# A change to a kernel

A Trainium2 kernel in Tile for eight cores. Each change is traced through the code before it is run; then its result is given, and at the end why.

## The inputs

From the reference program:

~~~python
kernel_name = 'mk_adaln_d1_jaxref_r8_571bf2'
~~~

The reference program's inputs, by name, type and shape, before any split over the cores:

~~~text
L0_attn_X: bfloat16 [4, 256, 256]
L0_attn_W_in: bfloat16 [768, 256]
L0_attn_b_in: bfloat16 [768]
L0_attn_W_out: bfloat16 [256, 256]
L0_attn_b_out: bfloat16 [256]
L0_ffn_router_w: bfloat16 [8, 256]
L0_ffn_Wg: bfloat16 [8, 704, 256]
L0_ffn_Wu: bfloat16 [8, 704, 256]
L0_ffn_Wd: bfloat16 [8, 256, 704]
L0_c: bfloat16 [4, 256]
L0_wmod: bfloat16 [256, 1536]
~~~

## The kernel

This version passes the check below.

~~~python
import numpy as np
import concourse.bass as bass
from concourse import mybir
from concourse.replica_groups import get_cc_xor_peer_info
BF = mybir.dt.bfloat16
FH = mybir.dt.float16
F32 = mybir.dt.float32
ACTF = mybir.ActivationFunctionType
ALU = mybir.AluOpType
AX = ("core_a", "core_b")
def input_shard_spec():
    return {
        "L0_attn_X": (AX, None, None),
        "L0_c": (AX, None),
        "L0_ffn_Wg": ("hbm", None, None),
        "L0_ffn_Wu": ("hbm", None, None),
        "L0_ffn_Wd": ("hbm", None, None),
    }
def _tables():
    inv = 1.0 / 10000.0 ** (np.arange(0, 128, 2, dtype=np.float64) / 128.0)
    fr = np.repeat(np.arange(256, dtype=np.float64)[:, None] * inv[None, :], 2, axis=1)
    sign = np.tile([-1.0, 1.0], 64)[None, :]
    cos, sin = np.cos(fr), np.sin(fr) * sign
    tok = lambda t: t.reshape(2, 128, 128).transpose(1, 0, 2).reshape(128, 256)
    cat = np.concatenate([np.eye(128), tok(cos), tok(sin), cos.T, sin.T], axis=1)
    return cat.astype(np.float16)
def kernel(tc, ins, outs):
    nc = tc.nc
    out = outs[0]
    X, C = ins["L0_attn_X"], ins["L0_c"]
    W_in, b_in = ins["L0_attn_W_in"], ins["L0_attn_b_in"]
    W_out, b_out = ins["L0_attn_W_out"], ins["L0_attn_b_out"]
    RW, Wg, Wu, Wd, WM = (ins["L0_ffn_router_w"], ins["L0_ffn_Wg"], ins["L0_ffn_Wu"],
                          ins["L0_ffn_Wd"], ins["L0_wmod"])
    V, S, G, T = nc.vector, nc.scalar, nc.gpsimd, nc.tensor
    tables = nc.inline_tensor(_tables(), name="const_tables")
    ET = mybir.EngineType
    with (
        tc.sbuf_pool(name="sb", bufs=1) as sb,
        tc.sbuf_pool(name="wk", bufs=3) as wk,
        tc.psum_pool(name="ps", bufs=8) as psp,
        tc.manual_schedule(engines={ET.PE, ET.Activation, ET.DVE, ET.Pool, ET.SP}),
    ):
        def ps(shape, dt=F32, name="ps"):
            return psp.tile(shape, dt, name=name, tag="ps")
        def swap(ap):
            return bass.AP(ap.tensor, ap.offset + 1, [*list(ap.ap)[:-1], [2, ap.shape[-1] // 2], [-1, 2]])
        x = sb.tile([128, 2, 256], BF, name="x")
        nc.sync.dma_start(out=x[:], in_=X[0].rearrange("(a p) d -> p a d", p=128))
        ccol = sb.tile([128, 2], BF, name="ccol")
        bocol = sb.tile([128, 2], BF, name="bocol")
        brow = sb.tile([1, 768], BF, name="brow")
        rw = sb.tile([8, 256], BF, name="rw")
        with nc.allow_non_contiguous_dma(reason="256 element vectors"):
            G.dma_start(out=ccol[:], in_=C[0].rearrange("(k p) -> p k", p=128))
            G.dma_start(out=bocol[:], in_=b_out[:].rearrange("(k p) -> p k", p=128))
        nc.sync.dma_start(out=brow[:], in_=b_in[:].rearrange("(o n) -> o n", o=1))
        tab = sb.tile([128, 1152], FH, name="tab")
        nc.sync.dma_start(out=tab[:, 0:128], in_=tables[:, 0:128])
        wmA = sb.tile([128, 2, 768], BF, name="wmA")
        wmB = sb.tile([128, 2, 768], BF, name="wmB")
        WMr = WM.rearrange("(k p) n -> p k n", p=128)
        nc.sync.dma_start(out=wmA[:], in_=WMr[:, :, 0:768])
        winT = sb.tile([128, 2, 768], BF, name="winT")
        nc.sync.dma_start(out=winT[:], in_=W_in[:, :], transpose=True)
        warm_in = sb.tile([1, 1], F32, name="warm_in")
        V.memset(warm_in[:], 0.0)
        warm_out = sb.tile([1, 1], F32, name="warm_out")
        S.activation(warm_out[:], warm_in[:], ACTF.Silu)
        nc.sync.dma_start(out=tab[:, 128:1152], in_=tables[:, 128:1152])
        woutT = sb.tile([128, 2, 256], BF, name="woutT")
        nc.sync.dma_start(out=woutT[:], in_=W_out[:, :], transpose=True)
        nc.sync.dma_start(out=wmB[:], in_=WMr[:, :, 768:1536])
        wgT, wuT, wdT = [], [], []
        for p in range(2):
            for (lst, W, nm) in ((wgT, Wg, "wg"), (wuT, Wu, "wu")):
                t = sb.tile([128, 2, 1408], BF, name=f"{nm}T{p}")
                nc.sync.dma_start(out=t[:], in_=W[2 * p:2 * p + 2].rearrange("e f d -> (e f) d"),
                                  transpose=True)
                lst.append(t)
            for q in range(2):
                e = 2 * p + q
                t = sb.tile([128, 6, 256], BF, name=f"wdT{e}")
                src = Wd[e]
                src = bass.AP(src.tensor, src.offset - 64 * q, [[704, 256], [1, 768]])
                nc.sync.dma_start(out=t[:], in_=src, transpose=True)
                wdT.append(t)
        ident = tab[:, 0:128]
        ones = sb.tile([128, 128], FH, name="ones")
        V.memset(ones[:], 1.0)
        onesr = sb.tile([1, 256], FH, name="onesr")
        V.memset(onesr[:], 1.0)
        mhalf = sb.tile([128, 2], F32, name="mhalf")
        V.memset(mhalf[:], -0.5)
        recvs = [sb.tile([128, 8, n], F32, name=f"recv{i}") for i, n in enumerate((128, 64, 64))]
        recv = [r[:].bitcast(BF) for r in recvs]
        V.memset(recvs[0][:], 0.0)
        two = lambda t: t.rearrange("p (i two) -> p i two", two=2)
        junk_ps = ps([128, 512], name="junk_ps")
        def warm(n, cols=512):
            for _ in range(n):
                T.matmul(junk_ps[:, 0:cols], ones[:],
                         ones[:].unsqueeze(1).to_broadcast([128, cols // 128, 128]), start=True, stop=True)
        warm(8)
        k_ps = [ps([128, 256], name=f"kps{a}") for a in range(2)]
        v_ps = ps([128, 2, 256], name="vps")
        q1_ps = ps([128, 2, 256], name="q1")
        q2_ps = ps([128, 256], name="q2")
        sf = sb.tile([128, 2], F32, name="sf")
        S.activation(sf[:], ccol[:], ACTF.Silu)
        shl = sb.tile([128, 2, 2], FH, name="shl")
        S.copy(shl[:, :, 0], sf[:])
        st1 = sb.tile([128, 2, 6], F32, name="st1")
        mv1 = sb.tile([128, 2, 2], F32, name="mv1")
        rs1 = sb.tile([128, 2], F32, name="rs1")
        xh = sb.tile([128, 2, 256], FH, name="xh")
        for a in range(2):
            V.bn_stats(st1[:, a], x[:, a])
        for a in range(2):
            V.bn_aggr(mv1[:, a], st1[:, a])
        V.tensor_scalar(rs1[:], mv1[:, :, 1], 1e-5, None, ALU.add)
        G.tensor_tensor(rs1[:], rs1[:], mhalf[:], ALU.pow)
        for a in range(2):
            V.tensor_scalar(xh[:, a], x[:, a], mv1[:, a, 0:1], None, ALU.subtract)
        V.tensor_tensor(shl[:, :, 1], sf[:], shl[:, :, 0], ALU.subtract)
        drs = sb.tile([128, 2, 128], FH, name="drs")
        for a in range(2):
            V.tensor_scalar(drs[:, a], ident, rs1[:, a:a + 1], None, ALU.mult)
        bqs = sb.tile([1, 128], BF, name="bqs")
        G.tensor_copy(two(bqs[:]), swap(brow[:, 0:128]))
        pid = G.partition_id()
        G.dma_start(out=rw[0:4], in_=RW[bass.ds((pid % 2) * 4, 4), :])
        G.dma_start(out=rw[4:8], in_=RW[bass.ds(4 - (pid % 2) * 4, 4), :])
        wqs = sb.tile([128, 2, 128], BF, name="wqs")
        for k in range(2):
            G.tensor_copy(two(wqs[:, k]), swap(winT[:, k, 0:128]))
        misc = ps([128, 512], name="misc")
        def mod_cols(w, c0):
            T.matmul(misc[:, c0 + 2:c0 + 4], onesr[:, 0:128], onesr[:, 0:2], start=True, stop=False)
            for j in range(6):
                for k in range(2):
                    for h in range(2 if j > 3 else 1):
                        T.matmul(misc[:, c0 + j:c0 + j + 1], w[:, k, j * 128:(j + 1) * 128], shl[:, k, h:h + 1],
                                 start=False, stop=(j == 5 and k + h == 2))
        def clamp_steps(src, name):
            mag = sb.tile([128, 2], F32, name=name + "mag")
            sg = sb.tile([128, 2], F32, name=name + "sg")
            sn = sb.tile([128, 2], F32, name=name + "sn")
            V.tensor_scalar(mag[:], src, 0.25, None, ALU.max)
            V.tensor_scalar(sg[:], src, -1.0, 0.25, ALU.mult, ALU.max)
            V.tensor_scalar(sn[:], src, 0.0, 2.0, ALU.is_ge, ALU.mult)
            yield mag
            V.tensor_tensor(mag[:], mag[:], sg[:], ALU.max)
            yield mag
            V.scalar_tensor_tensor(mag[:], sn[:], -1.0, mag[:], ALU.add, ALU.mult)
            yield mag
        mod_cols(wmA, 0)
        mc1 = sb.tile([128, 6], F32, name="mc1")
        S.copy(mc1[:], misc[:, 0:6])
        trs = [ps([128, 256], name=f"tr1{k}") for k in range(2)]
        for a in range(2):
            for k in range(2):
                T.matmul(trs[k][:, a * 128:(a + 1) * 128], xh[:, a, k * 128:(k + 1) * 128], drs[:, a],
                         start=True, stop=True)
        for a in range(2):
            T.matmul(k_ps[a][:], onesr[:, 0:128], brow[:, 256:512], start=True, stop=False)
        for a in range(2):
            T.matmul(v_ps[:, a], onesr[:, 0:128], brow[:, 512:768], start=(a == 0), stop=False)
        hT = sb.tile([128, 2, 256], FH, name="hT")
        for a in range(2):
            sl = slice(a * 128, (a + 1) * 128)
            V.tensor_scalar(hT[:, 0, sl], trs[0][:, sl], mc1[:, 2:3], mc1[:, 0:1], ALU.mult, ALU.add)
            S.activation(hT[:, 1, sl], trs[1][:, sl], ACTF.Identity, bias=mc1[:, 1:2], scale=mc1[:, 3:4])
        for a in range(2):
            for k in range(2):
                T.matmul(k_ps[a][:], hT[:, k, a * 128:(a + 1) * 128], winT[:, k, 256:512],
                         start=False, stop=(k == 1))
        for a in range(2):
            for k in range(2):
                T.matmul(v_ps[:, a], hT[:, k, a * 128:(a + 1) * 128], winT[:, k, 512:768],
                         start=False, stop=(a + k == 2))
        T.matmul(q1_ps[:, 0], brow[:, 0:128], onesr[:], start=True, stop=False)
        T.matmul(q1_ps[:, 1], bqs[:], onesr[:], start=False, stop=False)
        for k in range(2):
            T.matmul(q1_ps[:, 0], winT[:, k, 0:128], hT[:, k], start=False, stop=False)
            T.matmul(q1_ps[:, 1], wqs[:, k], hT[:, k], start=False, stop=(k == 1))
        T.matmul(q2_ps[:], brow[:, 128:256], onesr[:], start=True, stop=False)
        for k in range(2):
            T.matmul(q2_ps[:], winT[:, k, 128:256], hT[:, k], start=False, stop=(k == 1))
        ga_steps = clamp_steps(mc1[:, 4:6], "ga")
        ga = next(ga_steps)
        gabo = sb.tile([128, 2], F32, name="gabo")
        dg = sb.tile([128, 2, 128], FH, name="dg")
        dgb = sb.tile([128, 2, 128], FH, name="dgb")
        n2 = sb.tile([128, 2], F32, name="n2")
        junk = sb.tile([128, 2, 256], FH, name="junk")
        prod = sb.tile([128, 2, 256], FH, name="prod")
        t1 = sb.tile([128, 2, 128], FH, name="t1")
        t2 = sb.tile([128, 2, 128], FH, name="t2")
        kt = sb.tile([128, 2, 256], FH, name="kt")
        vt = sb.tile([128, 2, 256], FH, name="vt")
        cosK = tab[:, 128:384].rearrange("p (a d) -> p a d", a=2)
        sinK = tab[:, 384:640].rearrange("p (a i two) -> p a i two", a=2, two=2)
        V.tensor_copy(kt[:, 0], k_ps[0][:])
        S.activation(junk[:, 0], kt[:, 0], ACTF.Square, accum_out=n2[:, 0:1])
        next(ga_steps)
        V.tensor_copy(kt[:, 1], k_ps[1][:])
        S.activation(junk[:, 1], kt[:, 1], ACTF.Square, accum_out=n2[:, 1:2])
        next(ga_steps)
        S.copy(vt[:], v_ps[:])
        V.tensor_tensor(t1[:], kt[:, :, 0:128], cosK, ALU.mult)
        G.tensor_tensor(gabo[:], ga[:], bocol[:], ALU.mult)
        V.tensor_tensor(t2[:].rearrange("p a (i two) -> p a i two", two=2), swap(kt[:, :, 0:128]), sinK, ALU.mult)
        rnf = sb.tile([128, 2], F32, name="rnf")
        V.tensor_scalar(rnf[:], n2[:], 1e-24, None, ALU.max)
        G.tensor_tensor(rnf[:], rnf[:], mhalf[:], ALU.pow)
        V.tensor_tensor(kt[:, :, 0:128], t1[:], t2[:], ALU.add)
        for k in range(2):
            V.tensor_scalar(dg[:, k], ident, ga[:, k:k + 1], None, ALU.mult)
        for k in range(2):
            G.tensor_scalar(dgb[:, k], ident, gabo[:, k:k + 1], None, ALU.mult)
        q2 = sb.tile([128, 256], FH, name="q2s")
        qs = sb.tile([128, 2, 256], FH, name="qs")
        S.copy(qs[:], q1_ps[:])
        T.matmul(misc[:, 256:512], ones[:], dg[:].rearrange("p k d -> p (k d)"), start=True, stop=True)
        x2s = [ps([128, 256], name=f"x2{a}") for a in range(2)]
        for a in range(2):
            T.matmul(x2s[a][:], ident, x[:, a], start=True, stop=False)
            for k in range(2):
                T.matmul(x2s[a][:, k * 128:(k + 1) * 128], hT[:, k, a * 128:(a + 1) * 128], dg[:, k],
                         start=False, stop=False)
        grow = sb.tile([128, 256], FH, name="grow")
        S.copy(grow[:], misc[:, 256:512])
        S.copy(q2[:], q2_ps[:])
        V.tensor_tensor(prod[:], kt[:], vt[:], ALU.mult)
        rn = sb.tile([128, 2, 2], BF, name="rn")
        V.tensor_copy(rn[:, 0], rnf[:])
        V.tensor_tensor(qs[:, 0], qs[:, 0], tab[:, 640:896], ALU.mult)
        V.tensor_tensor(rn[:, 1], rnf[:], rn[:, 0], ALU.subtract)
        wog = sb.tile([128, 2, 256], FH, name="wog")
        V.tensor_tensor(wog[:], woutT[:], grow[:].unsqueeze(1).to_broadcast([128, 2, 256]), ALU.mult)
        V.tensor_tensor(qs[:, 1], qs[:, 1], tab[:, 896:1152], ALU.mult)
        A_ps = junk_ps[:, 0:2]
        for h in range(2):
            for d in range(2):
                for a in range(2):
                    T.matmul(A_ps[:, d:d + 1], prod[:, a, d * 128:(d + 1) * 128], rn[:, h, a:a + 1],
                             start=(d + h + a == 0), stop=(d + h + a == 3))
        for a in range(2):
            T.matmul(x2s[a][:], ones[:], dgb[:].rearrange("p k d -> p (k d)"), start=False, stop=False)
        wa = sb.tile([128, 2, 256], FH, name="wa")
        for k in (1, 0):
            V.tensor_scalar(wa[:, k], wog[:, k], A_ps[:, k:k + 1], None, ALU.mult)
        for a in range(2):
            T.matmul(x2s[a][:], q2[:, a * 128:(a + 1) * 128], wa[:, 1], start=False, stop=False)
        for a in range(2):
            for h in range(2):
                T.matmul(x2s[a][:], qs[:, h, a * 128:(a + 1) * 128], wa[:, 0], start=False, stop=(h == 1))
        mod_cols(wmB, 8)
        mc2 = sb.tile([128, 6], F32, name="mc2")
        for k in range(2):
            T.matmul(misc[:, 32 + 8 * k:40 + 8 * k], rw[:, k * 128:(k + 1) * 128], tab[0:8, 0:8],
                     start=(k == 0), stop=(k == 1))
        st2 = sb.tile([128, 2, 6], F32, name="st2")
        mv2 = sb.tile([128, 2, 2], F32, name="mv2")
        rs2 = sb.tile([128, 2], F32, name="rs2")
        nm2 = sb.tile([128, 2], F32, name="nm2")
        xc = sb.tile([128, 2, 256], FH, name="xc")
        drs2 = sb.tile([128, 2, 128], FH, name="drs2")
        for a in range(2):
            V.bn_stats(st2[:, a], x2s[a][:])
            V.bn_aggr(mv2[:, a], st2[:, a])
            V.tensor_scalar(rs2[:, a:a + 1], mv2[:, a, 1:2], 1e-5, None, ALU.add)
            V.tensor_scalar(nm2[:, a:a + 1], mv2[:, a, 0:1], -1.0, None, ALU.mult)
            G.tensor_tensor(rs2[:, a:a + 1], rs2[:, a:a + 1], mhalf[:, 0:1], ALU.pow)
            S.activation(xc[:, a], x2s[a][:], ACTF.Identity, bias=nm2[:, a:a + 1])
            if a == 0:
                S.copy(mc2[:], misc[:, 8:14])
        rT = sb.tile([128, 2, 8], BF, name="rT_s")
        S.copy(rT[:], misc[:, 32:48].rearrange("p (k e) -> p k e", k=2))
        dgB = sb.tile([128, 2, 128], FH, name="dgB")
        gbr = sb.tile([128, 256], FH, name="gbr_s")
        h2T = sb.tile([128, 2, 256], FH, name="h2T")
        warm(5)
        def transpose_tokens(a):
            tr2 = [ps([128, 128], name=f"tr2{a}{k}") for k in range(2)]
            for k in range(2):
                T.matmul(tr2[k][:], xc[:, a, k * 128:(k + 1) * 128], drs2[:, a], start=True, stop=True)
            return tr2
        def h2_tokens(a, tr2):
            sl = slice(a * 128, (a + 1) * 128)
            S.activation(h2T[:, 0, sl], tr2[0][:], ACTF.Identity, bias=mc2[:, 0:1], scale=mc2[:, 2:3])
            V.tensor_scalar(h2T[:, 1, sl], tr2[1][:], mc2[:, 3:4], mc2[:, 1:2], ALU.mult, ALU.add)
        gb_steps = clamp_steps(mc2[:, 4:6], "gb")
        gb = next(gb_steps)
        next(gb_steps)
        V.tensor_scalar(drs2[:, 0], ident, rs2[:, 0:1], None, ALU.mult)
        tr2a = transpose_tokens(0)
        next(gb_steps)
        for k in range(2):
            V.tensor_scalar(dgB[:, k], ident, gb[:, k:k + 1], None, ALU.mult)
        T.matmul(junk_ps[:, 0:256], ones[:], dgB[:].rearrange("p k d -> p (k d)"), start=True, stop=True)
        h2_tokens(0, tr2a)
        S.copy(gbr[:], junk_ps[:, 0:256])
        V.tensor_scalar(drs2[:, 1], ident, rs2[:, 1:2], None, ALU.mult)
        x2h = sb.tile([128, 2, 256], F32, name="x2h")
        def second_tokens():
            h2_tokens(1, transpose_tokens(1))
        crow = sb.tile([128, 6, 256], FH, name="crow")
        acts = {}
        def slot(j):
            return 3 * (j // 11) + (j % 11 > 4) + (j % 11 > 5)
        def weigh(t, g):
            tiles, toks = g
            w_ = toks.stop - toks.start
            i = 0
            while i < len(tiles):
                s0, n = slot(tiles[i]), 1
                step = slot(tiles[i + 1]) - s0 if i + 1 < len(tiles) else 0
                while i + n < len(tiles) and slot(tiles[i + n]) == s0 + n * step:
                    n += 1
                c = (crow[:, s0:s0 + n, toks] if step else
                     crow[:, s0, toks].unsqueeze(1).to_broadcast([128, n, w_]))
                r = t[:, i * w_:(i + n) * w_].rearrange("p (n w) -> p n w", n=n)
                V.tensor_tensor(r, r, c, ALU.mult)
                i += n
        def gate_up(g, between=None, weighed=True, after_sg=None, last=False):
            tiles, toks = g
            w_ = (toks.stop - toks.start)
            n = len(tiles)
            gp = ps([128, 512], name="gp")
            up = ps([128, 512], name="up")
            for (dst, w) in ((gp, wgT), (up, wuT)):
                if dst is up and between:
                    between()
                for i, j in enumerate(tiles):
                    t, jj = w[j // 11], j % 11
                    for k in range(2):
                        T.matmul(dst[:, i * w_:(i + 1) * w_], t[:, k, jj * 128:(jj + 1) * 128], h2T[:, k, toks],
                                 start=(k == 0), stop=(k == 1))
            sg = wk.tile([128, 512], BF, name="sg")
            S.activation(sg[:, 0:n * w_], gp[:, 0:n * w_], ACTF.Silu)
            if after_sg:
                after_sg()
            if weighed:
                weigh(sg, g)
            acts[g] = sg, up
            if not last:
                times_up(g)
        def times_up(g):
            sg, up = acts[g]
            n = len(g[0]) * (g[1].stop - g[1].start)
            acts[g] = at = wk.tile([128, 512], BF, name="at")
            V.tensor_tensor(at[:, 0:n], sg[:, 0:n], up[:, 0:n], ALU.mult)
        y = [sb.tile([128, 256], BF, name="y0")] + [sb.tile([128, 128], BF, name=f"y1{h}") for h in range(2)]
        ffn0 = sb.tile([128, 256], F32, name="ffn0")
        accs = {}
        done = {0: 0, 1: 0}
        def down(g):
            tiles, toks = g
            w_ = (toks.stop - toks.start)
            at = acts.pop(g)
            for a in range(toks.start // 128, toks.stop // 128):
                parts = (slice(0, 256),) if a == 0 else (slice(0, 128), slice(128, 256))
                for h, cols in enumerate(parts):
                    if (a, h) not in accs:
                        accs[a, h] = ps([128, 512], name=f"acc{a}{h}")
                    dst = accs[a, h][:, 0:cols.stop - cols.start]
                    for i, j in enumerate(tiles):
                        p, jj = j // 11, j % 11
                        w = wdT[2 * p][:, jj, cols] if jj < 6 else wdT[2 * p + 1][:, jj - 5, cols]
                        c0 = i * w_ + a * 128 - toks.start
                        T.matmul(dst, at[:, c0:c0 + 128], w, start=(done[a] + i == 0), stop=(done[a] + i == 21))
                    if done[a] + len(tiles) == 22:
                        if a == 0:
                            S.copy(ffn0[:], dst)
                            G.tensor_tensor(y[0][:], ffn0[:], x2h[:, 0], ALU.add)
                        else:
                            V.tensor_tensor(y[1 + h][:], dst, x2h[:, 1, cols], ALU.add)
                done[a] += len(tiles)
        def gate_wd(eng, e, lo, hi):
            w = wdT[e][:, lo:hi]
            eng.tensor_tensor(w, w, gbr[:].unsqueeze(1).to_broadcast([128, hi - lo, 256]), ALU.mult)
        def gate_shared(eng, p):
            eng.tensor_tensor(wdT[2 * p][64:128, 5], wdT[2 * p + 1][64:128, 0], gbr[64:128, :], ALU.mult)
        both = slice(0, 256)
        a0, a1 = slice(0, 128), slice(128, 256)
        groups = [((0, 1, 2, 3), a0), ((0, 1, 2, 3), a1), ((4, 5), both), ((6, 7), both), ((8, 9), both),
                  ((10,), both),
                  ((11, 12, 13, 14), a0), ((15, 16, 17), a0), ((18, 19, 20, 21), a0), ((11, 12, 13, 14), a1),
                  ((18, 19, 20, 21), a1), ((15, 16), a1), ((17,), a1)]
        lg = sb.tile([128, 2, 8], F32, name="lg_s")
        top = sb.tile([128, 2, 8], F32, name="top")
        mid = sb.tile([128, 2], F32, name="mid")
        th = sb.tile([128, 2, 4], F32, name="th")
        sel = sb.tile([128, 2, 4], F32, name="sel")
        comb = sb.tile([128, 2, 4], FH, name="comb")
        def route():
            for a in range(2):
                for k in range(2):
                    T.matmul(misc[:, 64 + 8 * a:72 + 8 * a], h2T[:, k, a * 128:(a + 1) * 128], rT[:, k, :],
                             start=(a + k == 0), stop=(a + k == 2))
            V.tensor_copy(lg[:], misc[:, 64:80].rearrange("p (a e) -> p a e", a=2))
            for a in range(2):
                V.max(top[:, a], lg[:, a, 0:8])
            V.tensor_tensor(mid[:], top[:, :, 0], top[:, :, 1], ALU.add)
            V.tensor_scalar(mid[:], mid[:], -0.5, None, ALU.mult)
            for a in range(2):
                V.tensor_scalar(sel[:, a], lg[:, a, 0:4], top[:, a, 1:2], 0.5, ALU.is_ge, ALU.mult)
            for a in range(2):
                S.activation(x2h[:, a], x2s[a][:], ACTF.Copy, scale=0.5)
            for a in range(2):
                S.activation(th[:, a], lg[:, a, 0:4], ACTF.Tanh, bias=mid[:, a:a + 1])
        gate_up(groups[0], second_tokens, weighed=False, after_sg=route)
        V.scalar_tensor_tensor(comb[:], th[:], 1.0, sel[:], ALU.add, ALU.mult)
        gate_wd(G, 0, 0, 4)
        gate_wd(G, 0, 4, 6)
        gate_shared(G, 0)
        gate_wd(G, 1, 1, 3)
        gate_wd(G, 1, 3, 6)
        G.memset(recvs[2][:], 0.0)
        G.memset(recvs[1][:], 0.0)
        gate_up(groups[1], weighed=False)
        gate_up(groups[2], weighed=False)
        for p in range(2):
            cps = ps([128, 2, 256], name="cps")
            for q in range(2):
                for a in range(2):
                    T.matmul(cps[:, q, a * 128:(a + 1) * 128],
                             comb[:, a, 2 * p + q:2 * p + q + 1].to_broadcast([128, 128]), ident,
                             start=True, stop=True)
            for q in range(2):
                S.copy(crow[:, 3 * p + 2 * q], cps[:, q])
        for g in groups[0:3]:
            if g is groups[2]:
                V.tensor_copy(crow[0:64, 1], crow[0:64, 0])
                V.tensor_copy(crow[64:128, 1], crow[64:128, 2])
            weigh(acts[g], g)
        for q in range(2):
            rows = slice(64 * q, 64 * q + 64)
            V.tensor_copy(crow[rows, 4], crow[rows, 3 + 2 * q])
        o = sb.tile([128, 2, 4, 256], BF, name="o")
        def gather(cc, send, wait):
            for arm in tc.SwitchCoreId([ET.Pool], n=128):
                r = arm.logical % 8
                info = get_cc_xor_peer_info(arm.logical, r)
                for i in send:
                    cc.remote_dma(recv[i][:, r], y[i][:], remote_sem=cc.sems[i],
                                  pid=info.peer_pid, routing_id=info.peer_routing_id,
                                  dma_engine_mask=info.peer_dma_mask)
                if r == 0:
                    total = sum(bin(get_cc_xor_peer_info(arm.logical + q, q).peer_dma_mask).count("1")
                                for q in range(8))
                    for i in wait:
                        cc.wait_inc(cc.sems[i], total, acquire=[recvs[i][:]])
        def pair_sum(i, pairs):
            cols = (slice(0, 256), slice(0, 128), slice(128, 256))[i]
            rr = recv[i][:, 2 * pairs.start:2 * pairs.stop].rearrange("p (b two) d -> p b two d", two=2)
            V.tensor_add(o[:, min(i, 1), pairs, cols], rr[:, :, 0], rr[:, :, 1])
        def store(a, pairs, queue):
            queue.dma_start(out=out[pairs, a * 128:(a + 1) * 128, :].rearrange("b p d -> p b d"), in_=o[:, a, pairs])
        def pair0_rest():
            for d in (4, 5):
                down(groups[d])
        for i in range(3, 10):
            gate_up(groups[i], pair0_rest if i == 6 else None)
            if i == 6:
                gate_wd(V, 2, 0, 4)
                gate_wd(G, 2, 4, 6)
            if i == 7:
                gate_shared(V, 1)
                gate_wd(V, 3, 1, 3)
                gate_wd(G, 3, 3, 6)
            for d in ((i - 3,) if i < 5 else (2, 3) if i == 5 else () if i in (6, 7) else (i - 2,)):
                down(groups[d])
        with tc.collective(replica_groups=[list(range(8))], shared_outs=[r[:] for r in recvs], sems=3) as cc:
            gate_up(groups[10])
            down(groups[8])
            gather(cc, (0,), ())
            for i in (11, 12):
                gate_up(groups[i], last=True)
            for i in (11, 12):
                times_up(groups[i])
            for i in range(9, 13):
                down(groups[i])
            gather(cc, (1, 2), (0,))
            gather(cc, (), (1,))
            gather(cc, (), (2,))
            lo, hi = slice(0, 2), slice(2, 4)
            pair_sum(0, lo)
            store(0, lo, nc.sync)
            pair_sum(0, hi)
            store(0, hi, nc.scalar)
            pair_sum(1, slice(0, 4))
            pair_sum(2, slice(0, 3))
            store(1, slice(0, 3), nc.sync)
            pair_sum(2, slice(3, 4))
            store(1, slice(3, 4), nc.scalar)
~~~

## The check

Each version is built for the chip and then run in the instruction-level simulator with its race detector on. The run must end, and the outputs must be finite and agree with the reference within bounds. A version can fail by a data race, a semaphore race, a deadlock, NaN or inf, wrong values, a read of memory that it has not written, or a refusal by the build. The simulator fills memory that was never written with NaN and refuses most reads of bytes that still belong to an earlier tile. Tile gives a tile its slot at its first write; tiles of one tag take their slots in the order in which the code first writes them, while other ready work may be reordered; a deadlock over slots is found when the kernel is built.

## Change 1, to the kernel above

~~~diff
--- before.py
+++ after.py
@@ -48,12 +48,13 @@
         x = sb.tile([128, 2, 256], BF, name="x")
         nc.sync.dma_start(out=x[:], in_=X[0].rearrange("(a p) d -> p a d", p=128))
         ccol = sb.tile([128, 2], BF, name="ccol")
-        bocol = sb.tile([128, 2], BF, name="bocol")
+        bocol = sb.tile([128, 2], F32, name="bocol")
+        bocol16 = sb.tile([128, 2], BF, name="bocol16")
         brow = sb.tile([1, 768], BF, name="brow")
         rw = sb.tile([8, 256], BF, name="rw")
         with nc.allow_non_contiguous_dma(reason="256 element vectors"):
             G.dma_start(out=ccol[:], in_=C[0].rearrange("(k p) -> p k", p=128))
-            G.dma_start(out=bocol[:], in_=b_out[:].rearrange("(k p) -> p k", p=128))
+            G.dma_start(out=bocol16[:], in_=b_out[:].rearrange("(k p) -> p k", p=128))
         nc.sync.dma_start(out=brow[:], in_=b_in[:].rearrange("(o n) -> o n", o=1))
         tab = sb.tile([128, 1152], FH, name="tab")
         nc.sync.dma_start(out=tab[:, 0:128], in_=tables[:, 0:128])
@@ -126,14 +127,10 @@
         drs = sb.tile([128, 2, 128], FH, name="drs")
         for a in range(2):
             V.tensor_scalar(drs[:, a], ident, rs1[:, a:a + 1], None, ALU.mult)
+        G.tensor_copy(bocol[:], bocol16[:])
         bqs = sb.tile([1, 128], BF, name="bqs")
         G.tensor_copy(two(bqs[:]), swap(brow[:, 0:128]))
-        pid = G.partition_id()
-        G.dma_start(out=rw[0:4], in_=RW[bass.ds((pid % 2) * 4, 4), :])
-        G.dma_start(out=rw[4:8], in_=RW[bass.ds(4 - (pid % 2) * 4, 4), :])
         wqs = sb.tile([128, 2, 128], BF, name="wqs")
-        for k in range(2):
-            G.tensor_copy(two(wqs[:, k]), swap(winT[:, k, 0:128]))
         misc = ps([128, 512], name="misc")
         def mod_cols(w, c0):
             T.matmul(misc[:, c0 + 2:c0 + 4], onesr[:, 0:128], onesr[:, 0:2], start=True, stop=False)
@@ -142,21 +139,23 @@
                     for h in range(2 if j > 3 else 1):
                         T.matmul(misc[:, c0 + j:c0 + j + 1], w[:, k, j * 128:(j + 1) * 128], shl[:, k, h:h + 1],
                                  start=False, stop=(j == 5 and k + h == 2))
-        def clamp_steps(src, name):
+        def clamp_steps(E, src, name):
             mag = sb.tile([128, 2], F32, name=name + "mag")
             sg = sb.tile([128, 2], F32, name=name + "sg")
             sn = sb.tile([128, 2], F32, name=name + "sn")
-            V.tensor_scalar(mag[:], src, 0.25, None, ALU.max)
-            V.tensor_scalar(sg[:], src, -1.0, 0.25, ALU.mult, ALU.max)
-            V.tensor_scalar(sn[:], src, 0.0, 2.0, ALU.is_ge, ALU.mult)
+            E.tensor_scalar(mag[:], src, 0.25, None, ALU.max)
+            E.tensor_scalar(sg[:], src, -1.0, 0.25, ALU.mult, ALU.max)
+            E.tensor_scalar(sn[:], src, 0.0, 2.0, ALU.is_ge, ALU.mult)
+            E.tensor_scalar(sn[:], sn[:], -1.0, None, ALU.add)
             yield mag
-            V.tensor_tensor(mag[:], mag[:], sg[:], ALU.max)
+            E.tensor_tensor(mag[:], mag[:], sg[:], ALU.max)
             yield mag
-            V.scalar_tensor_tensor(mag[:], sn[:], -1.0, mag[:], ALU.add, ALU.mult)
+            E.tensor_tensor(mag[:], sn[:], mag[:], ALU.mult)
             yield mag
         mod_cols(wmA, 0)
         mc1 = sb.tile([128, 6], F32, name="mc1")
         S.copy(mc1[:], misc[:, 0:6])
+        ga = list(clamp_steps(G, mc1[:, 4:6], "ga"))[-1]
         trs = [ps([128, 256], name=f"tr1{k}") for k in range(2)]
         for a in range(2):
             for k in range(2):
@@ -171,6 +170,10 @@
             sl = slice(a * 128, (a + 1) * 128)
             V.tensor_scalar(hT[:, 0, sl], trs[0][:, sl], mc1[:, 2:3], mc1[:, 0:1], ALU.mult, ALU.add)
             S.activation(hT[:, 1, sl], trs[1][:, sl], ACTF.Identity, bias=mc1[:, 1:2], scale=mc1[:, 3:4])
+        hb = sb.tile([128, 2, 256], FH, name="hb")
+        V.tensor_scalar(hb[:, 0], hT[:, 0], bocol[:, 0:1], None, ALU.add)
+        G.tensor_scalar(hb[:, 1], hT[:, 1], bocol[:, 1:2], None, ALU.add)
+        S.copy(wqs[:].rearrange("p k (i two) -> p k i two", two=2), swap(winT[:, :, 0:128]))
         for a in range(2):
             for k in range(2):
                 T.matmul(k_ps[a][:], hT[:, k, a * 128:(a + 1) * 128], winT[:, k, 256:512],
@@ -187,11 +190,7 @@
         T.matmul(q2_ps[:], brow[:, 128:256], onesr[:], start=True, stop=False)
         for k in range(2):
             T.matmul(q2_ps[:], winT[:, k, 128:256], hT[:, k], start=False, stop=(k == 1))
-        ga_steps = clamp_steps(mc1[:, 4:6], "ga")
-        ga = next(ga_steps)
-        gabo = sb.tile([128, 2], F32, name="gabo")
         dg = sb.tile([128, 2, 128], FH, name="dg")
-        dgb = sb.tile([128, 2, 128], FH, name="dgb")
         n2 = sb.tile([128, 2], F32, name="n2")
         junk = sb.tile([128, 2, 256], FH, name="junk")
         prod = sb.tile([128, 2, 256], FH, name="prod")
@@ -203,22 +202,20 @@
         sinK = tab[:, 384:640].rearrange("p (a i two) -> p a i two", a=2, two=2)
         V.tensor_copy(kt[:, 0], k_ps[0][:])
         S.activation(junk[:, 0], kt[:, 0], ACTF.Square, accum_out=n2[:, 0:1])
-        next(ga_steps)
         V.tensor_copy(kt[:, 1], k_ps[1][:])
         S.activation(junk[:, 1], kt[:, 1], ACTF.Square, accum_out=n2[:, 1:2])
-        next(ga_steps)
         S.copy(vt[:], v_ps[:])
+        V.tensor_scalar(dg[:, 0], ident, ga[:, 0:1], None, ALU.mult)
         V.tensor_tensor(t1[:], kt[:, :, 0:128], cosK, ALU.mult)
-        G.tensor_tensor(gabo[:], ga[:], bocol[:], ALU.mult)
         V.tensor_tensor(t2[:].rearrange("p a (i two) -> p a i two", two=2), swap(kt[:, :, 0:128]), sinK, ALU.mult)
         rnf = sb.tile([128, 2], F32, name="rnf")
         V.tensor_scalar(rnf[:], n2[:], 1e-24, None, ALU.max)
         G.tensor_tensor(rnf[:], rnf[:], mhalf[:], ALU.pow)
+        pid = G.partition_id()
+        G.dma_start(out=rw[0:4], in_=RW[bass.ds((pid % 2) * 4, 4), :])
+        G.dma_start(out=rw[4:8], in_=RW[bass.ds(4 - (pid % 2) * 4, 4), :])
+        V.tensor_scalar(dg[:, 1], ident, ga[:, 1:2], None, ALU.mult)
         V.tensor_tensor(kt[:, :, 0:128], t1[:], t2[:], ALU.add)
-        for k in range(2):
-            V.tensor_scalar(dg[:, k], ident, ga[:, k:k + 1], None, ALU.mult)
-        for k in range(2):
-            G.tensor_scalar(dgb[:, k], ident, gabo[:, k:k + 1], None, ALU.mult)
         q2 = sb.tile([128, 256], FH, name="q2s")
         qs = sb.tile([128, 2, 256], FH, name="qs")
         S.copy(qs[:], q1_ps[:])
@@ -227,7 +224,7 @@
         for a in range(2):
             T.matmul(x2s[a][:], ident, x[:, a], start=True, stop=False)
             for k in range(2):
-                T.matmul(x2s[a][:, k * 128:(k + 1) * 128], hT[:, k, a * 128:(a + 1) * 128], dg[:, k],
+                T.matmul(x2s[a][:, k * 128:(k + 1) * 128], hb[:, k, a * 128:(a + 1) * 128], dg[:, k],
                          start=False, stop=False)
         grow = sb.tile([128, 256], FH, name="grow")
         S.copy(grow[:], misc[:, 256:512])
@@ -235,19 +232,17 @@
         V.tensor_tensor(prod[:], kt[:], vt[:], ALU.mult)
         rn = sb.tile([128, 2, 2], BF, name="rn")
         V.tensor_copy(rn[:, 0], rnf[:])
+        V.tensor_tensor(rn[:, 1], rnf[:], rn[:, 0], ALU.subtract)
+        G.tensor_tensor(qs[:, 1], qs[:, 1], tab[:, 896:1152], ALU.mult)
         V.tensor_tensor(qs[:, 0], qs[:, 0], tab[:, 640:896], ALU.mult)
-        V.tensor_tensor(rn[:, 1], rnf[:], rn[:, 0], ALU.subtract)
         wog = sb.tile([128, 2, 256], FH, name="wog")
         V.tensor_tensor(wog[:], woutT[:], grow[:].unsqueeze(1).to_broadcast([128, 2, 256]), ALU.mult)
-        V.tensor_tensor(qs[:, 1], qs[:, 1], tab[:, 896:1152], ALU.mult)
         A_ps = junk_ps[:, 0:2]
         for h in range(2):
             for d in range(2):
                 for a in range(2):
                     T.matmul(A_ps[:, d:d + 1], prod[:, a, d * 128:(d + 1) * 128], rn[:, h, a:a + 1],
                              start=(d + h + a == 0), stop=(d + h + a == 3))
-        for a in range(2):
-            T.matmul(x2s[a][:], ones[:], dgb[:].rearrange("p k d -> p (k d)"), start=False, stop=False)
         wa = sb.tile([128, 2, 256], FH, name="wa")
         for k in (1, 0):
             V.tensor_scalar(wa[:, k], wog[:, k], A_ps[:, k:k + 1], None, ALU.mult)
@@ -269,6 +264,8 @@
         drs2 = sb.tile([128, 2, 128], FH, name="drs2")
         for a in range(2):
             V.bn_stats(st2[:, a], x2s[a][:])
+            if a == 1:
+                V.tensor_scalar(drs2[:, 0], ident, rs2[:, 0:1], None, ALU.mult)
             V.bn_aggr(mv2[:, a], st2[:, a])
             V.tensor_scalar(rs2[:, a:a + 1], mv2[:, a, 1:2], 1e-5, None, ALU.add)
             V.tensor_scalar(nm2[:, a:a + 1], mv2[:, a, 0:1], -1.0, None, ALU.mult)
@@ -291,21 +288,17 @@
             sl = slice(a * 128, (a + 1) * 128)
             S.activation(h2T[:, 0, sl], tr2[0][:], ACTF.Identity, bias=mc2[:, 0:1], scale=mc2[:, 2:3])
             V.tensor_scalar(h2T[:, 1, sl], tr2[1][:], mc2[:, 3:4], mc2[:, 1:2], ALU.mult, ALU.add)
-        gb_steps = clamp_steps(mc2[:, 4:6], "gb")
-        gb = next(gb_steps)
-        next(gb_steps)
-        V.tensor_scalar(drs2[:, 0], ident, rs2[:, 0:1], None, ALU.mult)
         tr2a = transpose_tokens(0)
-        next(gb_steps)
-        for k in range(2):
-            V.tensor_scalar(dgB[:, k], ident, gb[:, k:k + 1], None, ALU.mult)
-        T.matmul(junk_ps[:, 0:256], ones[:], dgB[:].rearrange("p k d -> p (k d)"), start=True, stop=True)
         h2_tokens(0, tr2a)
-        S.copy(gbr[:], junk_ps[:, 0:256])
         V.tensor_scalar(drs2[:, 1], ident, rs2[:, 1:2], None, ALU.mult)
         x2h = sb.tile([128, 2, 256], F32, name="x2h")
         def second_tokens():
             h2_tokens(1, transpose_tokens(1))
+            gb = list(clamp_steps(V, mc2[:, 4:6], "gb"))[-1]
+            for k in range(2):
+                V.tensor_scalar(dgB[:, k], ident, gb[:, k:k + 1], None, ALU.mult)
+            S.activation(x2h[:, 0], x2s[0][:], ACTF.Copy, scale=0.5)
+            S.activation(x2h[:, 1], x2s[1][:], ACTF.Copy, scale=0.5)
         crow = sb.tile([128, 6, 256], FH, name="crow")
         acts = {}
         def slot(j):
@@ -324,31 +317,32 @@
                 r = t[:, i * w_:(i + n) * w_].rearrange("p (n w) -> p n w", n=n)
                 V.tensor_tensor(r, r, c, ALU.mult)
                 i += n
-        def gate_up(g, between=None, weighed=True, after_sg=None, last=False):
+        banks = {}
+        def project(g, w, name):
             tiles, toks = g
-            w_ = (toks.stop - toks.start)
-            n = len(tiles)
-            gp = ps([128, 512], name="gp")
-            up = ps([128, 512], name="up")
-            for (dst, w) in ((gp, wgT), (up, wuT)):
-                if dst is up and between:
-                    between()
-                for i, j in enumerate(tiles):
-                    t, jj = w[j // 11], j % 11
-                    for k in range(2):
-                        T.matmul(dst[:, i * w_:(i + 1) * w_], t[:, k, jj * 128:(jj + 1) * 128], h2T[:, k, toks],
-                                 start=(k == 0), stop=(k == 1))
-            sg = wk.tile([128, 512], BF, name="sg")
-            S.activation(sg[:, 0:n * w_], gp[:, 0:n * w_], ACTF.Silu)
-            if after_sg:
-                after_sg()
+            w_ = toks.stop - toks.start
+            banks[g, name] = dst = ps([128, 512], name=name)
+            for i, j in enumerate(tiles):
+                t, jj = w[j // 11], j % 11
+                for k in range(2):
+                    T.matmul(dst[:, i * w_:(i + 1) * w_], t[:, k, jj * 128:(jj + 1) * 128], h2T[:, k, toks],
+                             start=(k == 0), stop=(k == 1))
+        def silu(g):
+            n = len(g[0]) * (g[1].stop - g[1].start)
+            banks[g, "sg"] = sg = wk.tile([128, 512], BF, name="sg")
+            S.activation(sg[:, 0:n], banks.pop((g, "gp"))[:, 0:n], ACTF.Silu)
+        def gate_up(g, between=None, weighed=True, last=False):
+            project(g, wgT, "gp")
+            if between:
+                between()
+            project(g, wuT, "up")
+            silu(g)
             if weighed:
-                weigh(sg, g)
-            acts[g] = sg, up
+                weigh(banks[g, "sg"], g)
             if not last:
                 times_up(g)
         def times_up(g):
-            sg, up = acts[g]
+            sg, up = banks.pop((g, "sg")), banks.pop((g, "up"))
             n = len(g[0]) * (g[1].stop - g[1].start)
             acts[g] = at = wk.tile([128, 512], BF, name="at")
             V.tensor_tensor(at[:, 0:n], sg[:, 0:n], up[:, 0:n], ALU.mult)
@@ -408,10 +402,18 @@
             for a in range(2):
                 V.tensor_scalar(sel[:, a], lg[:, a, 0:4], top[:, a, 1:2], 0.5, ALU.is_ge, ALU.mult)
             for a in range(2):
-                S.activation(x2h[:, a], x2s[a][:], ACTF.Copy, scale=0.5)
-            for a in range(2):
                 S.activation(th[:, a], lg[:, a, 0:4], ACTF.Tanh, bias=mid[:, a:a + 1])
-        gate_up(groups[0], second_tokens, weighed=False, after_sg=route)
+        project(groups[0], wgT, "gp")
+        second_tokens()
+        project(groups[1], wgT, "gp")
+        silu(groups[0])
+        T.matmul(misc[:, 256:512], ones[:], dgB[:].rearrange("p k d -> p (k d)"), start=True, stop=True)
+        S.copy(gbr[:], misc[:, 256:512])
+        route()
+        silu(groups[1])
+        project(groups[0], wuT, "up")
+        project(groups[1], wuT, "up")
+        times_up(groups[0])
         V.scalar_tensor_tensor(comb[:], th[:], 1.0, sel[:], ALU.add, ALU.mult)
         gate_wd(G, 0, 0, 4)
         gate_wd(G, 0, 4, 6)
@@ -420,7 +422,7 @@
         gate_wd(G, 1, 3, 6)
         G.memset(recvs[2][:], 0.0)
         G.memset(recvs[1][:], 0.0)
-        gate_up(groups[1], weighed=False)
+        times_up(groups[1])
         gate_up(groups[2], weighed=False)
         for p in range(2):
             cps = ps([128, 2, 256], name="cps")
~~~

### Trace

1. The diff, hunk by hunk.
 - `bocol` becomes F32; a new BF `bocol16` takes the `b_out` DMA.
 - `G.tensor_copy(bocol, bocol16)` is added; the `pid`/`rw` DMAs and the Pool `wqs` copies leave this place.
 - `clamp_steps` takes an engine; `scalar_tensor_tensor` splits into an add on `sn` and a product. `ga` is made on G at once.
 - `hb` [128,2,256] FH is added, on V and G. `wqs` is now one ScalarE copy.
 - `gabo` and `dgb` go; the `dg` halves move; the `rw` DMAs land after the `rnf` pow.
 - The x2 matmul reads `hb`; the `dgb` matmuls go; `qs[:,1]` moves to G.
 - `drs2[:,0]` moves into the statistics loop.
 - The `gb` work and the `x2h` copies move into `second_tokens`; the gbr matmul goes from `junk_ps` to `misc[:,256:512]`.
 - `gate_up` splits into `project`, `silu` and `times_up` with a `banks` dict; groups 0 and 1 interleave.

2. Bias algebra. Before, x2 got `hT*ga` plus `ones @ diag(ga*bo)`, that is h*ga + bo*ga in each token row. Now `hb[:,k] = hT[:,k] + bocol[:,k:k+1]`, and `hb.T @ dg[:,k]` gives (h+bo)*ga. `bocol` comes from "(k p) -> p k", so chunk k and partition p match those of `hT`. `hT` itself is untouched for k, v and q. The one added rounding is fp16 on h+bo; `dgb` was fp16 as well. The value is kept.

3. Who writes `bocol`? The DMA writes `bocol16`, G copies it to `bocol`, and both `hb` lines come later in the text. Tile tracks these dependencies. Both pointer scalars are fp32 in SBUF. Closed by `G.tensor_copy(bocol[:], bocol16[:])`.

4. Clamp algebra. Old: (sn-1)*max(mag,sg). New: sn is 2*(src>=0), then `sn + -1.0`, then `sn*mag` after the max. This is identical, with sign +1 or -1. `list(...)[-1]` runs the generator to its end, so the last product is issued. On G, `src` is `mc1[:,4:6]`, which is SBUF, so the Trainium skill's rule that GpSimd cannot touch PSUM is met. Every element stays in its partition, hence with its own Q7 core. For `gb`, `mc2` is SBUF too.

5. `wqs` on ScalarE. `swap(winT[:,:,0:128])` gives dims [partition],[k,2],[2,64],[-1,2] at offset+1; the output view is [128,2,64,2]. Shapes agree, and element 2i receives 2i+1 and the reverse. For k=1, i=63 the source columns are 127 then 126, in bounds. The q1 matmuls `T.matmul(q1_ps[:, 1], wqs[:, k], ...)` follow in the text, so the read comes after the write. There are three free dims, within the 4-D layout of an operand.

6. Does moving `rw` leave it unwritten at a read? The first reader is `rw[:, k*128...]` after `mod_cols(wmB, 8)`. Both halves, rows 0:4 and 4:8, are issued by G after the `rnf` pow, textually earlier. No earlier reader exists.

7. First PSUM phase, eight slots. First writes run junk, misc, tr10, tr11, k0, k1, v, q1: full. q2 is ninth and needs a `tr1`, freed by the hT reads on V and S. x2s0 takes the other; x2s1 takes k0 after `V.tensor_copy(kt[:, 0], k_ps[0][:])`. Do the new waits block that? V runs hT, `hb[:,0]` (waits on S's hT? no, on its own hT and `bocol`), kt0, kt1, `dg[:,0]` (waits on G's `ga`). G's `ga` waits on `mc1`, which needs only `mod_cols(wmA)`; G's `hb[:,1]` waits on S's hT. S runs hT, `wqs`, Square0, Square1, vt, qs. PE's k matmuls need only hT and winT, so nothing points back. `dg[:,1]` follows `rnf` on V, which needs the S squares; these need kt only. No cycle.

8. x2 accumulation. `start=True` comes with `ident, x`, then the hb pieces, then q2 and qs with `stop=(h == 1)`. The removed `dgb` matmul was a middle one, so neither the start nor the stop is lost. `qs[:,1]` is multiplied on G, `qs[:,0]` on V, each once, before the readers; `S.copy(qs)` precedes both.

9. `drs2[:,0]` at a==1 reads `rs2[:,0:1]`, whose pow on G was emitted in trip a=0. V waits for G, and G needs only V's a=0 add. `transpose_tokens(0)` reads it afterwards; `drs2[:,1]` is still written before `second_tokens`.

10. Sharing `misc` for gbr. Could `start=True` at columns 256:512 break an open group? By the Trainium skill, it clears bits over the whole bank, not data. The mod_cols(wmB) and rT groups were finished earlier, and their data are copied to `mc2` and `rT`. `route` then opens its own group at 64:80 with start at a+k==0; its four matmuls are consecutive on PE, with no start between them. Its first write comes after `S.copy(gbr[:], misc[:,256:512])` in the same bank; Tile serializes same-bank accesses of two engines within a tensor. The grow matmul of the same columns is long read. This closes.

11. Second PSUM phase. First writes: tr200, tr201, gp0, tr210, tr211, gp1, up0, up1, gp2, up2, cps. Last use of junk is now `warm(5)`. Live before gp1: misc, x2s0, x2s1, gp0, tr210, tr211 = 6, once h2_tokens(0) frees the first pair. gp1 makes 7, up0 8; up1 needs one of tr21 or x2s, freed by h2_tokens(1) and the x2h copies, all inside `second_tokens`, or gp0 by silu(0).
 Orders: PE gp0, tr21, gp1, gbr, route, up0, up1. S h2T, x2h0, x2h1, silu0, gbr copy, tanh, silu1. V h2T, gb clamp, dgB, lg and top and mid, sel, times_up0, comb, times_up1.
 The gbr matmul waits on V's dgB; route's matmul on S's gbr copy; S's tanh on V's mid; times_up0 on up0. Every edge points back to earlier text. No cycle.

12. `banks` bookkeeping. For groups 0 and 1, `project` stores gp, `silu` pops gp and stores sg, `project` stores up, `times_up` pops sg and up and writes `acts[g] = at`. Later `weigh(acts[g], g)` sees `at` for groups 0 to 2, as before. In the middle, i=6, `gate_up` runs `pair0_rest` between, weighs sg, then times_up. Groups 11 and 12 with `last=True` leave sg and up in `banks` until the explicit `times_up`. Each key is popped once.

13. wk slots, three per tag. sg0, sg1, sg2 are released by times_up 0 to 2. The fourth `at` (group 3) waits for `down(groups[0])`, which needs V's earlier weighing, G's earlier `gate_wd(G, 0, 0, 4)` and PE; PE's gate_up(3) matmuls do not need that `at`. No cycle.

14. Other reads: `dgB` is filled in `second_tokens` before the gbr matmul; `gbr` is copied before the first `gate_wd(G,0,0,4)`; `x2h` is written before the final adds, still 0.5*x2; `h2T` for a1 is written before `project(groups[1])` and `route`. SBUF grows by about half a KiB net. Collective and remote-DMA lines are untouched, and the recv memsets keep their place.

15. Weighing. No fault was found. The riskiest new access is the gbr matmul into `misc` beside route's logits in one bank; it closes by `S.copy(gbr[:], misc[:, 256:512])` standing before `route()` with same-bank ordering. A residual doubt is whether the build accepts each moved form, such as `is_ge` on GpSimd or the ScalarE copy with a negative step; the Trainium skill does not say. The forecast is a pass.

Verdict before the run: it passes the check (chance of passing: 88 in 100).

### Result

The version was refused by the build.

~~~text
AssertionError: tensor_tensor on nc.gpsimd: max with in0 dt.float32, in1 dt.float32 and out dt.float32 has no Pool-engine datapath: with a floating-point out the Pool engine runs only pow, or add, subtract and mult on floating-point inputs (neuron-cc: NCC_IBIR766 "the Pool engine only supports pow/add/subtract/mult for float TensorTensor", or NCC_IXCG966 / NCC_IXCG083 when in0 is a 32- or 64-bit integer); use nc.vector.tensor_tensor
~~~

## Trying a fix

The message refuses one Pool form: `tensor_tensor` with `max`, where in0, in1 and out are all float32. The line is `E.tensor_tensor(mag[:], mag[:], sg[:], ALU.max)`, whose tiles `mag` and `sg` are F32. The change set it off by `clamp_steps(G, mc1[:, 4:6], "ga")`, which turns E into `nc.gpsimd`; before, V ran this line. Step 4 checked memory and algebra but not the operation.

A repair that keeps the clamp on Pool can form max(src, 0.25, -src) with pow, add, subtract or mult between tensors. At least one of max(src, 0.25) and max(-src, 0.25) is 0.25, so their sum less 0.25 is that maximum. Taking 0.25 off the first before the add is exact in fp32 here, and keeps the gate on Pool, as the change wants. The other new Pool `tensor_tensor` lines use mult.

~~~diff
--- before.py
+++ after.py
@@ -144,10 +144,10 @@
             sg = sb.tile([128, 2], F32, name=name + "sg")
             sn = sb.tile([128, 2], F32, name=name + "sn")
-            E.tensor_scalar(mag[:], src, 0.25, None, ALU.max)
+            E.tensor_scalar(mag[:], src, 0.25, -0.25, ALU.max, ALU.add)
             E.tensor_scalar(sg[:], src, -1.0, 0.25, ALU.mult, ALU.max)
             E.tensor_scalar(sn[:], src, 0.0, 2.0, ALU.is_ge, ALU.mult)
             E.tensor_scalar(sn[:], sn[:], -1.0, None, ALU.add)
             yield mag
-            E.tensor_tensor(mag[:], mag[:], sg[:], ALU.max)
+            E.tensor_tensor(mag[:], mag[:], sg[:], ALU.add)
             yield mag
             E.tensor_tensor(mag[:], sn[:], mag[:], ALU.mult)
~~~

The float `tensor_tensor` becomes an add, which the message lists for Pool. For src above 0.25 the sum is (src - 0.25) + 0.25, below -0.25 it is 0 - src, and between them it is 0.25, so values stay. No tile, slot or wait is added. The risks are the `max` and `add` pair in one Pool `tensor_scalar`, and a fault further on in the large change that this refusal hid; the former is small. Chance of passing: 84 in 100.

The patched version passed the check.

The pass confirms that the build takes Pool `tensor_scalar` with `ALU.max, ALU.add` and that outputs stay within bounds; it does not show the bit-exactness, which rests on the arithmetic, and the patched version was not run on a chip. The patch cures the fault for the check. It gives up no overlap and no part of the change, and the code shows no other place to mend.

## Why change 1 failed

The rule that decides comes from the message: with a floating-point output, Pool's `tensor_tensor` is limited to pow, or to add, subtract and mult on floating-point inputs. Before the change the clamp was protected by running on `V`; with `V` in place of `E`, as for `gb`, the same line remains legal.

On a chip. The build refuses this version, so no program exists and nothing reaches a chip.

The trace in hindsight. Step 4 went wrong. Its points on the sign algebra, the generator's end, PSUM and the Q7 cores hold, but it never asked whether Pool has each op in each instruction form. In the kernel before the change the Pool `tensor_tensor` calls use only `pow`, `mult` and `add`, a warning that two-tensor `max` was new on that engine. That pattern alone proves nothing; the checker's rule decides.

Step 15 raised acceptance by the build as a residual doubt, but pointed at "`is_ge` on GpSimd" and the ScalarE copy. Both stand in the patched version: `E.tensor_scalar(sn[:], src, 0.0, 2.0, ALU.is_ge, ALU.mult)` still runs with `G`, and the copy is unchanged. The forecast of a pass left that doubt open. The trace named no fault, and it ranked the gbr matmul into `misc` as the riskiest new access, which the patched version keeps.

To carry over. When a helper that ran on VectorE is moved to GpSimd, check each instruction form together with its op and dtypes: the build accepts floating-point `tensor_scalar` with `max` on Pool here, but refuses `tensor_tensor` with `max`.
